# Sixth x-tile slot borrowed from a weight-piece buffer for the first part of the token loop, and w2 pieces read as contiguous columns

A Trainium2 kernel in raw Bass for eight cores, reviewed for correctness before it was run.

## The reference

~~~python
import numpy as np
import jax
import jax.numpy as jnp
def _softmax(x, axis=-1):
    return jax.nn.softmax(x, axis=axis)
def _gelu(x):
    return jax.nn.gelu(x, approximate=True)
def _silu(x):
    return jax.nn.silu(x)
def _sigmoid(x):
    return jax.nn.sigmoid(x)
def _layernorm(x, axis=-1, eps=1e-5):
    m = jnp.mean(x, axis=axis, keepdims=True)
    v = jnp.var(x, axis=axis, keepdims=True)
    return (x - m) / jnp.sqrt(v + eps)
def _scatter_add(tgt, idx, src, axis=0):
    return tgt.at[idx].add(src)
def _segment_sum(src, seg, n):
    return jax.ops.segment_sum(src, seg, n)
kernel_name = 'mk_sandwich_d1_jaxref_1024_9a4362'
def setup_inputs(seed: int = 0):
    np.random.seed(seed)
    _w = jnp.asarray
    def _L0_attn_setup():
        import jax, jax.numpy as jnp
        import numpy as np
        D = 1024
        H = 16
        DK = D // H
        CHUNK = 64
        EPS = 1e-05
        def _layernorm_noaffine(k):
            mu = jnp.mean(k, axis=-1, keepdims=True)
            var = jnp.mean((k - mu) ** 2, axis=-1, keepdims=True)
            return (k - mu) / jnp.sqrt(var + EPS)
        def _linear_attn(x, W_qkv, W_o):
            B, L, Dm = x.shape
            qkv = (x @ W_qkv).reshape(B, L, 3, H, DK)
            q, k, v = (qkv[:, :, 0], qkv[:, :, 1], qkv[:, :, 2])
            k = _layernorm_noaffine(k)
            nC = L // CHUNK
            to_chunks = lambda t: t.reshape(B, nC, CHUNK, H, DK).transpose(1, 0, 2, 3, 4)
            qc, kc, vc = (to_chunks(q), to_chunks(k), to_chunks(v))
            causal = jnp.tril(jnp.ones((CHUNK, CHUNK), dtype=bool))
            def step(S, chunk):
                q_c, k_c, v_c = chunk
                inter = jnp.einsum('bhde,bthe->bthd', S, q_c)
                scores = jnp.einsum('bthd,bshd->bhts', q_c, k_c)
                scores = jnp.where(causal, scores, 0.0)
                intra = jnp.einsum('bhts,bshd->bthd', scores, v_c)
                S = S + jnp.einsum('bthd,bthe->bhde', v_c, k_c)
                return (S, inter + intra)
            S0 = jnp.zeros((B, H, DK, DK), dtype=x.dtype)
            _, ys = jax.lax.scan(step, S0, (qc, kc, vc))
            y = ys.transpose(1, 0, 2, 3, 4).reshape(B, L, Dm)
            return y @ W_o
        key = jax.random.key(seed)
        k1, k2, k3 = jax.random.split(key, 3)
        x = jax.random.normal(k1, (4, 4096, D), dtype=jnp.float32)
        W_qkv = jax.random.normal(k2, (D, 3 * D), dtype=jnp.float32) * 0.02
        W_o = jax.random.normal(k3, (D, D), dtype=jnp.float32) * 0.02
        return {'x': x, 'W_qkv': W_qkv, 'W_o': W_o}
    _L0_attn_in = _L0_attn_setup()
    def _L0_ffn_setup():
        import jax, jax.numpy as jnp
        import numpy as np
        EPS = 1e-05
        def act_quant(x):
            scale = 127.0 / jnp.clip(jnp.max(jnp.abs(x), axis=-1, keepdims=True), EPS, None)
            xq = jnp.clip(jnp.round(x * scale), -128.0, 127.0)
            return (xq, scale)
        def weight_quant(w):
            scale = 1.0 / jnp.clip(jnp.mean(jnp.abs(w)), EPS, None)
            wq = jnp.clip(jnp.round(w * scale), -1.0, 1.0)
            return (wq, scale)
        def qlinear(x, w, b):
            xq, sx = act_quant(x)
            wq, sw = weight_quant(w)
            y = jnp.einsum('bsd,hd->bsh', xq, wq) / (sx * sw)
            return y + b
        def layernorm(x, gamma, beta):
            mu = jnp.mean(x, axis=-1, keepdims=True)
            var = jnp.mean(jnp.square(x - mu), axis=-1, keepdims=True)
            return (x - mu) * jax.lax.rsqrt(var + EPS) * gamma + beta
        key = jax.random.key(seed)
        ks = jax.random.split(key, 6)
        dim, hidden = (1024, 4096)
        B, S = (4, 2048)
        x = jax.random.normal(ks[0], (B, S, dim), dtype=jnp.float32)
        w1 = jax.random.normal(ks[1], (hidden, dim), dtype=jnp.float32) * (1.0 / np.sqrt(dim))
        b1 = jnp.zeros((hidden,), dtype=jnp.float32)
        w2 = jax.random.normal(ks[2], (dim, hidden), dtype=jnp.float32) * (1.0 / np.sqrt(hidden))
        b2 = jnp.zeros((dim,), dtype=jnp.float32)
        gamma = jnp.ones((dim,), dtype=jnp.float32)
        beta = jnp.zeros((dim,), dtype=jnp.float32)
        return {'x': x, 'w1': w1, 'b1': b1, 'w2': w2, 'b2': b2, 'gamma': gamma, 'beta': beta}
    _L0_ffn_in = _L0_ffn_setup()
    _d = {
        "L0_attn_x": _L0_attn_in["x"],
        "L0_attn_W_qkv": _L0_attn_in["W_qkv"],
        "L0_attn_W_o": _L0_attn_in["W_o"],
        "L0_ffn_w1": _L0_ffn_in["w1"],
        "L0_ffn_b1": _L0_ffn_in["b1"],
        "L0_ffn_w2": _L0_ffn_in["w2"],
        "L0_ffn_b2": _L0_ffn_in["b2"],
        "L0_ffn_gamma": _L0_ffn_in["gamma"],
        "L0_ffn_beta": _L0_ffn_in["beta"],
    }
    _x0 = _d["L0_attn_x"]
    _d["L0_attn_x"] = jax.random.normal(jax.random.fold_in(jax.random.key(seed), 1), (8, 4096, 1024), dtype=_x0.dtype)
    del _x0
    return _d
def reference(L0_attn_x, L0_attn_W_qkv, L0_attn_W_o, L0_ffn_w1, L0_ffn_b1, L0_ffn_w2, L0_ffn_b2, L0_ffn_gamma, L0_ffn_beta):
    def _L0_attn_ref(x, W_qkv, W_o):
        import jax, jax.numpy as jnp
        import numpy as np
        D = 1024
        H = 16
        DK = D // H
        CHUNK = 64
        EPS = 1e-05
        def _layernorm_noaffine(k):
            mu = jnp.mean(k, axis=-1, keepdims=True)
            var = jnp.mean((k - mu) ** 2, axis=-1, keepdims=True)
            return (k - mu) / jnp.sqrt(var + EPS)
        def _linear_attn(x, W_qkv, W_o):
            B, L, Dm = x.shape
            qkv = (x @ W_qkv).reshape(B, L, 3, H, DK)
            q, k, v = (qkv[:, :, 0], qkv[:, :, 1], qkv[:, :, 2])
            k = _layernorm_noaffine(k)
            nC = L // CHUNK
            to_chunks = lambda t: t.reshape(B, nC, CHUNK, H, DK).transpose(1, 0, 2, 3, 4)
            qc, kc, vc = (to_chunks(q), to_chunks(k), to_chunks(v))
            causal = jnp.tril(jnp.ones((CHUNK, CHUNK), dtype=bool))
            def step(S, chunk):
                q_c, k_c, v_c = chunk
                inter = jnp.einsum('bhde,bthe->bthd', S, q_c)
                scores = jnp.einsum('bthd,bshd->bhts', q_c, k_c)
                scores = jnp.where(causal, scores, 0.0)
                intra = jnp.einsum('bhts,bshd->bthd', scores, v_c)
                S = S + jnp.einsum('bthd,bthe->bhde', v_c, k_c)
                return (S, inter + intra)
            S0 = jnp.zeros((B, H, DK, DK), dtype=x.dtype)
            _, ys = jax.lax.scan(step, S0, (qc, kc, vc))
            y = ys.transpose(1, 0, 2, 3, 4).reshape(B, L, Dm)
            return y @ W_o
        return _linear_attn(x, W_qkv, W_o)
    def _L0_ffn_ref(x, w1, b1, w2, b2, gamma, beta):
        import jax, jax.numpy as jnp
        import numpy as np
        EPS = 1e-05
        def act_quant(x):
            scale = 127.0 / jnp.clip(jnp.max(jnp.abs(x), axis=-1, keepdims=True), EPS, None)
            xq = jnp.clip(jnp.round(x * scale), -128.0, 127.0)
            return (xq, scale)
        def weight_quant(w):
            scale = 1.0 / jnp.clip(jnp.mean(jnp.abs(w)), EPS, None)
            wq = jnp.clip(jnp.round(w * scale), -1.0, 1.0)
            return (wq, scale)
        def qlinear(x, w, b):
            xq, sx = act_quant(x)
            wq, sw = weight_quant(w)
            y = jnp.einsum('bsd,hd->bsh', xq, wq) / (sx * sw)
            return y + b
        def layernorm(x, gamma, beta):
            mu = jnp.mean(x, axis=-1, keepdims=True)
            var = jnp.mean(jnp.square(x - mu), axis=-1, keepdims=True)
            return (x - mu) * jax.lax.rsqrt(var + EPS) * gamma + beta
        h = layernorm(x, gamma, beta)
        h = qlinear(h, w1, b1)
        h = jax.nn.gelu(h, approximate=False)
        out = qlinear(h, w2, b2)
        return out
    x = L0_attn_x
    x = x + _layernorm(_L0_attn_ref(_layernorm(x, axis=-1), L0_attn_W_qkv, L0_attn_W_o), axis=-1)
    x = x + _layernorm(_L0_ffn_ref(_layernorm(x, axis=-1), L0_ffn_w1, L0_ffn_b1, L0_ffn_w2, L0_ffn_b2, L0_ffn_gamma, L0_ffn_beta), axis=-1)
    return x
~~~

## The kernel before

This version passed the check below.

Parts that the change does not touch are left out, as marked.

~~~python
import numpy as np
import contextlib
import concourse.bass as bass
import concourse.mybir as mybir
from concourse.bass_utils import run_bass_kernel_spmd
F32 = mybir.dt.float32
BF16 = mybir.dt.bfloat16
FP8 = mybir.dt.float8e4
I32 = mybir.dt.int32
AF = mybir.ActivationFunctionType
ALU = mybir.AluOpType
AX = mybir.AxisListType
M32 = 12582912.0
EPS = 1e-5
D = 1024
HID = 4096
NWP = 32
def build(NT=4096):
    T = NT // 128
    assert T == 32
    nc = bass.Bass("TRN2", target_bir_lowering=False)
    x_h = nc.dram_tensor("x", [NT, D], F32, kind="ExternalInput").ap()
    wqkv_h = nc.dram_tensor("w_qkv", [D, 3 * D], F32, kind="ExternalInput").ap()
    wo_h = nc.dram_tensor("w_o", [D, D], F32, kind="ExternalInput").ap()
    w1_h = nc.dram_tensor("w1", [HID, D], F32, kind="ExternalInput").ap()
    b1_h = nc.dram_tensor("b1", [1, HID], F32, kind="ExternalInput").ap()
    w2_h = nc.dram_tensor("w2", [D, HID], F32, kind="ExternalInput").ap()
    b2_h = nc.dram_tensor("b2", [1, D], F32, kind="ExternalInput").ap()
    gamma_h = nc.dram_tensor("gamma", [1, D], F32, kind="ExternalInput").ap()
    beta_h = nc.dram_tensor("beta", [1, D], F32, kind="ExternalInput").ap()
    out_h = nc.dram_tensor("out", [NT, D], F32, kind="ExternalOutput").ap()
    x1_h = nc.dram_tensor("x1s", [NT, D], F32, kind="Internal").ap()
    es = contextlib.ExitStack()
    SB_BYTES = 212768
    arena = es.enter_context(nc.sbuf_tensor("arena", [128, SB_BYTES // 4], F32))
    base = (nc.sbuf_base - SB_BYTES + 31) // 32 * 32
    def at(name, off, shape, dt):
        return nc.alloc_sbuf_tensor_at(name, [128] + shape, dt, offset=base + off).ap()
    O_WQA = 0
    O_WQB = O_WQA + 8192
    O_WK = O_WQB + 8192
    O_WV = O_WK + 16384
    O_WO = O_WV + 16384
    O_W1 = O_WO + 16384
    O_W2 = O_W1 + 32768
    O_X = O_W2 + 32768
    O_H1T = O_X + 20480
    O_H1F = O_H1T + 2048
    O_KT = O_H1F + 8192
    O_KF = O_KT + 4096
    O_QFA = O_KF + 4096
    O_QFB = O_QFA + 4096
    O_V = O_QFB + 2048
    O_Y = O_V + 2048
    O_SBD = O_Y + 2048
    O_SC = O_SBD + 2048
    O_KSQ = O_SC + 4096
    O_JUNK = O_KSQ + 4096
    O_PC = O_JUNK + 1024
    O_LT = O_PC + 8192
    O_WQT = O_LT + 4096
    O_MASK = O_WQT + 4096
    O_ONES = O_MASK + 256
    O_B1R = O_ONES + 512
    O_ID = O_B1R + 2048
    O_ST = O_ID + 256
    assert O_ST + 1600 <= SB_BYTES
    wq = at("wq", O_WQA, [8, 1024], BF16)
    wk = at("wk", O_WK, [8, 1024], BF16)
# ... lines 70 to 73 left out
    w2p = at("w2p", O_W2, [8, 16, 128], BF16)
    w2q = w2p.bitcast(FP8).rearrange("p c b (n e) -> p c b n e", e=2)
    kst = at("kst", O_W1, [8, 1024], F32)
    wost = at("wost", O_W2, [8, 1024], F32)
    xs = at("xs", O_X, [5, 1024], F32)
    h1t = [at("h1t0", O_H1T, [1024], BF16), at("h1t1", O_KF + 2048, [1024], BF16)]
    h1f = at("h1f", O_H1F, [2, 8, 2, 128], BF16)
# ... lines 81 to 89 left out
    junk = at("junk", O_JUNK, [512], BF16)
    pc = at("pc", O_PC, [2, 1024], F32)
    pc1 = at("pc1", O_W1, [8, 1024], F32)
    pc2 = at("pc2", O_W2, [8, 1024], F32)
# ... lines 94 to 116 left out
    def cols(n):
        a = _sc[0]
        _sc[0] += n
        assert _sc[0] <= 400
        return st[:, a:a + n]
    epsv, eps2v = cols(1), cols(1)
    bn1, mv1, sd1, r1, nb1 = cols(12), cols(4), cols(2), cols(2), cols(2)
# ... lines 124 to 133 left out
    def c1(ap, i):
        return ap[:, i:i + 1]
    PP = [es.enter_context(nc.psum_tensor(f"pp{i}", [128, 1024], F32)) for i in range(3)]
    PZ = es.enter_context(nc.psum_tensor("pz", [128, 1024], F32))
    PM = PZ[:, 0:512]
    PSS = PZ[:, 512:1024]
    def nK(t):
        return 0 if t == 0 else 3 + 7 * (t - 1) + t % 2
    def nQ(i):
        return 1 if i < 0 else 3 + 7 * i + i % 2
    def nV(t):
        return 2 if t == 0 else 3 + 7 * (t - 1) + 4
    def nSC(t, g):
        return 3 + 7 * t + 2 + g
    def nY(t):
        return 3 + 7 * t + 5
    def nWO(t):
        return 3 + 7 * t + 6
    def nF(t, s):
        if t == 0:
            return 3 + 7 * (T - 1) + (0, 1, 4, 7)[s]
        return 3 + 7 * T + 1 + 4 * (t - 1) + s
    def pair(n):
        return PP[n % 3]
    def half(n, h):
        return PP[n % 3][:, h * 512:(h + 1) * 512]
    def sem(name):
        return es.enter_context(nc.semaphore(name))
    s_fr = [sem(f"pair_emptied{i}") for i in range(3)]
    def emptied(n, h=1):
        return 2 * (n // 3) + 1 + h
    def before(n, h=1):
        return 2 * (n // 3) - 1 + h
    s_xld = [sem(f"x_loaded{i}") for i in range(5)]
    s_xst = [sem(f"x1_stored{i}") for i in range(5)]
    s_ost = [sem(f"out_stored{i}") for i in range(5)]
    s_kld = [sem(f"wk_loaded{i}") for i in range(8)]
    s_old = [sem(f"wo_loaded{i}") for i in range(8)]
    s_qld, s_vld = sem("wq_loaded"), sem("wv_loaded")
    s_kc, s_oc = sem("wk_centred"), sem("wo_centred")
    s_b1 = sem("b1_loaded")
    s_b1s = sem("b1_split")
    s_b1r = sem("b1_rows")
    s_cst, s_iota, s_S0 = sem("constants"), sem("iota"), sem("state_zero")
    s_bn1, s_sd1, s_r1, s_h1 = sem("ln1_stats"), sem("ln1_sd"), sem("ln1_r"), sem("h1")
    s_sd2, s_bn3, s_sd3 = sem("ln2_sd"), sem("ln3_stats"), sem("ln3_sd")
    s_ksq, s_ksr, s_ksd = sem("k_squares"), sem("k_sums"), sem("k_sd")
    s_h1tp = [sem(f"h1_transposed{i}") for i in range(2)]
    s_ktr, s_kf = sem("pe_k_turned"), sem("k_turned_out")
    s_K, s_Q, s_V = sem("pe_k"), sem("pe_q"), sem("pe_v")
    s_sc, s_Y, s_upd, s_wo = sem("pe_scores"), sem("pe_y"), sem("pe_state"), sem("pe_wo")
    s_S = sem("state_out")
    s_pl = [sem(f"piece_loaded{i}") for i in range(18)]
    s_abs, s_vabs = sem("piece_summed"), sem("piece_summed_by_dve")
    s_lt, s_q = sem("piece_lt"), sem("piece_quantized")
    s_wtp = [sem(f"piece_transposed{i}") for i in range(4)]
    s_tot, s_mm, s_th = sem("w_total"), sem("pe_w_mean"), sem("w_threshold")
    s_gbl = [sem(f"affine_loaded{i}") for i in range(3)]
    s_xq1 = sem("xq1")
    s_xq1tp = [sem(f"xq1_transposed{i}") for i in range(2)]
    s_f1, s_f2 = sem("pe_ffn1"), sem("pe_ffn2")
    s_xq2 = sem("xq2")
    s_xq2tp = [sem(f"xq2_transposed{i}") for i in range(4)]
    s_z, s_bn5, s_sd5, s_r5, s_zn, s_out = (sem("z_out"), sem("ln5_stats"), sem("ln5_sd"),
                                            sem("ln5_r"), sem("zn"), sem("out_ready"))
    gap, hold = 12, (7, 5)
    order = []
    for k in range(2):
        rest = list(range(hold[k], NWP))
        order.append(rest[:-hold[k]])
        for j, o in zip(range(hold[k]), rest[-hold[k]:]):
            order[k] += [j, o]
    line = [("sum", 0, j) for j in order[0]] + [("sum", 1, j) for j in order[1][:gap]]
    for j in range(NWP - gap):
        line += [("sum", 1, order[1][gap + j]), ("quant", 0, j)]
    line += [("quant", 0, j) for j in range(NWP - gap, NWP)]
    line += [("quant", 1, j) for j in range(NWP)]
    first, last = 1, T - 1
    def cost(p):
        if p[0] == "sum":
            return 1.0
        return 1.6 if p[1] == 0 or p[2] < 24 else 2.4
    share = sum(cost(p) for p in line) / (last - first + 1)
    plan = [[] for _ in range(T)]
    spent, i = 0.0, first
    for p in line:
        while i < last and spent >= share * (i - first + 1):
            i += 1
        plan[i].append(p)
        spent += cost(p)
    last_sum = [max(i for i in range(T) if any(p[:2] == ("sum", k) for p in plan[i]))
                for k in range(2)]
    assert all(p[0] == "sum" or last_sum[p[1]] + 2 <= i for i in range(T) for p in plan[i])
    pieces = [p for row in plan for p in row]
    assert len(pieces) == 4 * NWP
    place = {p: q for q, p in enumerate(pieces)}
    def on_dve(p):
        return p[0] == "sum" and (p[2] < hold[p[1]]
                                  or place[p] < NWP + gap and place[p] % 4 == 1)
    nsum = [sum(1 for p in pieces[:q] if p[0] == "sum" and not on_dve(p))
            for q in range(len(pieces) + 1)]
    nvsum = [sum(1 for p in pieces[:q] if on_dve(p)) for q in range(len(pieces) + 1)]
    nqua = [sum(1 for p in pieces[:q] if p[0] == "quant") for q in range(len(pieces) + 1)]
    bufs = ([pc[:, k] for k in range(2)] + [pc1[:, k] for k in range(8)]
            + [pc2[:, k] for k in range(8)])
    covered = ([4 * NWP] * 2 + [place[("quant", 0, 4 * k)] for k in range(8)]
               + [place[("quant", 1, 4 * k)] for k in range(8)])
    held = [-1] * 10 + [8] * 8
    count = [0] * 18
    loads, where, prior = [], {}, {}
    for p in pieces:
        if p[0] == "quant" and p[2] < hold[p[1]]:
            where[p] = where[("sum", p[1], p[2])]
            continue
        stays = p[0] == "sum" and p[2] < hold[p[1]]
        end = place[("quant", p[1], p[2])] if stays else place[p]
        own = range(2 + 8 * p[1], 10 + 8 * p[1]) if stays else range(18)
        z = min((b for b in own if end < covered[b]), key=lambda b: held[b])
        count[z] += 1
        where[p] = (z, 16 * count[z])
        prior[p] = (held[z], count[z] > 1)
        held[z] = end
        loads.append(p)
    def piece_buf(p):
        return bufs[where[p][0]], s_pl[where[p][0]], where[p][1]
    def sums_under(k, z):
        under = [place[p] for p in pieces
                 if p[0] == "sum" and not on_dve(p) and where[p][0] == 2 + 8 * k + z // 4]
        return nsum[max(under)] + 1 if under else 0
    def q_of(t, j):
        return qfa[:, (t // 2) % 2, j, t % 2, :] if j < 4 else qfb[:, j - 4, t % 2, :]
    def slot(k):
        return xs[:, k % 5]
    def loaded(k):
        return 16 * (k // 5 + 1)
    def piece_src(p):
        j = p[2]
        if p[1] == 0:
            return w1_h[j * 128:(j + 1) * 128, :]
        return (w2_h[(j // 4) * 128:(j // 4 + 1) * 128, :]
                .rearrange("p (e b n) -> p e b n", e=2, b=4)[:, :, j % 4, :])
    es.enter_context(nc.Block())
    def pe_program(PE):
        def proj(u, n, wt, sem_done, halves=(0, 1)):
            hf = h1f[:, (u // 2) % 2, :, u % 2, :]
            for h in halves:
                if before(n, h) > 0:
                    PE.wait_ge(s_fr[n % 3], before(n, h))
                for kk in range(8):
                    if n == 0 and h == 0:
                        PE.wait_ge(s_kc, kk + 1)
                    mi = PE.matmul(half(n, h), lhsT=hf[:, kk, :],
                                   rhs=wt[:, kk, h * 512:(h + 1) * 512],
                                   start=(kk == 0), stop=(kk == 7))
                mi.then_inc(sem_done, 1)
        def q_half(i):
            n = nQ(i)
            p, m0 = (i + 1) // 2, 4 * (1 - i % 2)
            hf = h1f[:, p % 2].rearrange("p k a n -> p k (a n)")
            if i < 0:
                PE.wait_ge(s_qld, 16)
            for r in range(2):
                PE.wait_ge(s_h1tp[r], 16 * (p + 1))
            for h in range(2):
                if before(n, h) > 0:
                    PE.wait_ge(s_fr[n % 3], before(n, h))
                for m in range(2 * h, 2 * h + 2):
                    for kk in range(8):
# ... lines 302 to 326 left out
        def attend(t):
            n = nY(t)
            PE.wait_ge(s_fr[n % 3], before(n))
            if t == 0:
                PE.wait_ge(s_S0, 1)
            else:
                PE.wait_ge(s_S, 2 * t)
            for j in range(8):
# ... lines 335 to 347 left out
        def state(t):
            for h in range(16):
                par, j = h % 2, h // 2
                mi = PE.matmul(PSS[par * 64:par * 64 + 64, j * 64:(j + 1) * 64],
                               lhsT=kt[:, t % 2, h * 64:(h + 1) * 64],
                               rhs=vt[:, h * 64:(h + 1) * 64],
                               start=(t == 0 and h < 2), stop=True,
                               tile_position=(0, par * 64), skip_group_check=True)
            mi.then_inc(s_upd, 1)
        def out_proj(t):
            n = nWO(t)
            PE.wait_ge(s_fr[nY(t) % 3], emptied(nY(t)))
            for h in range(2):
                PE.wait_ge(s_fr[n % 3], before(n, h))
                for kk in range(8):
                    if t == 0 and h == 0:
                        PE.wait_ge(s_oc, kk + 1)
                    mi = PE.matmul(half(n, h), lhsT=yf[:, kk, :],
# ... lines 366 to 372 left out
            for s in slabs:
                n = nF(t, s)
                PE.wait_ge(s_fr[n % 3], before(n))
                for h in range(2):
                    b = 2 * s + h
                    g = b % 4
                    PE.matmul(half(n, h), lhsT=xf[32 * g:32 * g + 4, 8, :],
                              rhs=b1r[32 * g:32 * g + 4, (b // 4) * 512:(b // 4) * 512 + 512],
                              start=True, stop=False, tile_position=(32 * g, 0),
                              skip_group_check=True)
            for s in slabs:
                n = nF(t, s)
                for h in range(2):
                    c0 = (2 * s + h) * 512
                    for kk in range(8):
                        mi = PE.matmul(half(n, h), lhsT=xf[:, kk, :],
                                       rhs=w1q[:, c0 // 128:c0 // 128 + 4, kk % 4, :, kk // 4],
                                       start=False, stop=(kk == 7), skip_group_check=True)
                mi.then_inc(s_f1, 1)
        def ffn2(t):
            for h in range(2):
                if t >= 1:
                    PE.wait_ge(s_z, 2 * (t - 1) + h + 1)
                for kk in range(32):
                    if h == 0 and kk % 8 == 0:
                        PE.wait_ge(s_xq2tp[kk // 8], 16 * (t + 1))
                    mi = PE.matmul(PZ[:, h * 512:(h + 1) * 512], lhsT=xq2f[:, t % 2, kk, :],
                                   rhs=w2q[:, 4 * h:4 * h + 4, kk % 16, :, kk // 16],
                                   start=(kk == 0), stop=(kk == 31))
                mi.then_inc(s_f2, 1)
        PE.wait_ge(s_cst, 1)
        for i in range(-1, T):
            t, u = i, i + 1
            if u < T and i % 2 == 0:
                q_half(i)
            if u < T:
                PE.wait_ge(s_h1tp[u % 2], 16 * (u // 2 + 1))
                proj(u, nK(u), wk, s_K)
            else:
                for k in range(4):
                    PE.wait_ge(s_wtp[k], 16 * NWP // 4)
                PE.wait_ge(s_b1r, 16 * 16)
                ffn1(0, [0])
            if u < T and i % 2:
                q_half(i)
            if u == T:
                ffn1(0, [1])
            if t >= 0:
                PE.wait_ge(s_kf, 2 * t + 2)
                g = t - t % 2
                PE.wait_ge(s_fr[nQ(g - 1) % 3], emptied(nQ(g - 1)))
                PE.wait_ge(s_fr[nQ(g) % 3], emptied(nQ(g)))
                scores(t, 0)
                scores(t, 1)
            if u < T:
                if u == 0:
                    PE.wait_ge(s_vld, 16)
                proj(u, nV(u), wv, s_V, (0,))
            else:
                ffn1(0, [2])
            if t >= 0:
                attend(t)
                if t < T - 1:
                    state(t)
            for k in range(2):
                if t == last_sum[k] + 1:
                    PE.wait_ge(s_tot, k + 1)
                    PE.wait_ge(s_kf, 2 * u)
                    PE.matmul(PM[:, k:k + 1], lhsT=ones[:], rhs=c1(tot, k), start=True,
                              stop=True, skip_group_check=True).then_inc(s_mm, 1)
                    PE.wait_ge(s_th, k + 1)
            if u < T:
                turn_k(u, 0)
                proj(u, nV(u), wv, s_V, (1,))
                turn_k(u, 1)
            if t >= 0:
                out_proj(t)
        ffn1(0, [3])
        for t in range(T):
            if t + 1 < T:
                ffn1(t + 1, [0, 1])
                ffn1(t + 1, [2, 3])
            if t == 0:
                for k in range(4):
                    PE.wait_ge(s_wtp[k], 16 * 2 * NWP // 4)
            ffn2(t)
    def dve_program(V):
        def ln1(t):
            xb = slot(t)
            V.wait_ge(s_xld[t % 5], loaded(t))
            V.bn_stats(out=bn1[:, 0:6], in_=xb[:, 0:512])
            V.bn_stats(out=bn1[:, 6:12], in_=xb[:, 512:1024])
            V.drain()
            V.bn_aggr(out=mv1[:, 2 * (t % 2):2 * (t % 2) + 2], in_=bn1[:]).then_inc(s_bn1, 1)
        def ln1_r(t):
            p = t % 2
            V.wait_ge(s_sd1, t + 1)
            V.reciprocal(out=c1(r1, p), in_=c1(sd1, p))
            V.drain()
            V.tensor_scalar(out=c1(nb1, p), in0=c1(mv1, 2 * p), scalar1=c1(r1, p),
                            scalar2=-1.0, op0=ALU.mult, op1=ALU.mult).then_inc(s_r1, 1)
        def x1(t):
            n = nWO(t)
            xb = slot(t)
            V.wait_ge(s_sd2, t + 1)
            V.reciprocal(out=r2, in_=c1(sd2, t % 2))
            V.drain()
            for h in range(2):
                V.scalar_tensor_tensor(out=xb[:, h * 512:(h + 1) * 512], in0=half(n, h),
                                       scalar=r2, in1=xb[:, h * 512:(h + 1) * 512],
                                       op0=ALU.mult, op1=ALU.add).then_inc(s_fr[n % 3], 1)
        def ln3(t):
            xb = slot(t)
            V.drain()
            V.bn_stats(out=bn3[:, 0:6], in_=xb[:, 0:512])
            V.bn_stats(out=bn3[:, 6:12], in_=xb[:, 512:1024])
            V.drain()
            V.bn_aggr(out=mv3[:, 2 * t:2 * t + 2], in_=bn3[:]).then_inc(s_bn3, 1)
        def masks(t):
            if t >= 1:
# ... lines 493 to 515 left out
        def piece_vsum(p):
            buf, s_ld, landed = piece_buf(p)
            V.wait_ge(s_ld, landed)
            V.tensor_reduce(out=c1((acc1, acc2)[p[1]], p[2]), in_=buf, axis=AX.X, op=ALU.add,
                            apply_absolute_value=True).then_inc(s_vabs, 1)
        def quant_piece(p):
            j = nqua[place[p]]
            V.wait_ge(s_lt, j + 1)
            if j >= 4:
# ... lines 525 to 527 left out
                                   scalar=c1(th, p[1]),
                                   in1=lt[:, j % 2].rearrange("p (e n) -> p e n", e=2),
                                   op0=ALU.is_gt, op1=ALU.subtract,
                                   saturate=False).then_inc(s_q, 1)
        def take_piece(p):
            if p[0] == "sum":
                piece_vsum(p)
            else:
                quant_piece(p)
        def w_total(k):
            V.wait_ge(s_abs, nsum[max(place[("sum", k, j)] for j in range(NWP)) + 1])
            V.drain()
            V.tensor_reduce(out=c1(tot, k), in_=(acc1, acc2)[k], axis=AX.X,
                            op=ALU.add).then_inc(s_tot, 1)
        def w_threshold(k):
            V.wait_ge(s_mm, k + 1)
            V.tensor_scalar(out=c1(wm, k), in0=PM[:, k:k + 1], scalar1=1.0 / (D * HID),
                            scalar2=EPS, op0=ALU.mult, op1=ALU.max)
            V.drain()
            V.tensor_scalar(out=c1(wms, k), in0=c1(wm, k), scalar1=1.0 / 127.0,
                            scalar2=None, op0=ALU.mult)
            V.tensor_scalar(out=c1(th, k), in0=c1(wm, k), scalar1=0.5, scalar2=None,
                            op0=ALU.mult)
            V.tensor_scalar(out=c1(nth, k), in0=c1(wm, k), scalar1=-0.5, scalar2=None,
                            op0=ALU.mult)
            V.drain().then_inc(s_th, 1)
        def front_a(t):
            V.wait_ge(s_xld[(T + t) % 5], loaded(T + t))
            if t == 0:
                V.wait_ge(s_gbl[0], 16)
                V.wait_ge(s_gbl[1], 16)
            if t < 2:
                V.memset(xq1t[t][:, 1024:1152], 0.0)
            V.scalar_tensor_tensor(out=h4[:], in0=slot(T + t), scalar=c1(mv3, 2 * t),
                                   in1=gam[:], op0=ALU.subtract, op1=ALU.mult)
            V.drain()
            V.scalar_tensor_tensor(out=h4[:], in0=h4[:], scalar=c1(c3, t), in1=bet[:],
                                   op0=ALU.mult, op1=ALU.add)
        def front_b(t):
            p = t % 2
            V.drain()
            V.tensor_reduce(out=am1, in_=h4[:], axis=AX.X, op=ALU.max,
                            apply_absolute_value=True)
            V.drain()
            V.tensor_scalar(out=am1, in0=am1, scalar1=EPS, scalar2=None, op0=ALU.max)
            V.drain()
            V.reciprocal(out=s1, in_=am1)
            V.tensor_scalar(out=c1(dq1, p), in0=am1, scalar1=c1(wms, 0), scalar2=None,
                            op0=ALU.mult)
            V.drain()
            V.tensor_scalar(out=s1, in0=s1, scalar1=127.0, scalar2=None, op0=ALU.mult)
            V.reciprocal(out=ss1, in_=c1(dq1, p))
            V.drain()
            V.tensor_scalar(out=h4[:], in0=h4[:], scalar1=s1, scalar2=M32,
                            op0=ALU.mult, op1=ALU.add)
# ... lines 583 to 640 left out
        def final(t):
            V.wait_ge(s_zn, t + 1)
            V.tensor_tensor(out=slot(T + t), in0=zb[:, t % 2], in1=slot(T + t),
                            op=ALU.add).then_inc(s_out, 1)
        def wo_centred(chunks):
# ... lines 646 to 683 left out
        for i in range(-1, T + 1):
# ... lines 685 to 691 left out
            for k in range(2):
                if t == last_sum[k] + 1:
                    w_total(k)
            now = [p for p in plan[t] if p[0] == "quant" or on_dve(p)] if 0 <= t < T else []
            for p in now[:1]:
                take_piece(p)
            if 0 <= t < T:
# ... lines 699 to 709 left out
            if 0 <= t - 1 < T:
                V.wait_ge(s_sd3, t)
                V.reciprocal(out=c1(c3, t - 1), in_=c1(sd3, (t - 1) % 2))
            for p in now[1:2]:
                take_piece(p)
            if u < T:
# ... lines 716 to 718 left out
            if t == T - 2:
                front_a(0)
                front_b(0)
            for p in now[2:]:
                take_piece(p)
            if t == T - 1:
# ... lines 725 to 749 left out
    def act_program(A):
# ... lines 751 to 755 left out
        def h1(t):
            A.wait_ge(s_r1, t + 1)
            if t >= 2:
                A.wait_ge(s_h1tp[t % 2], 16 * (t // 2))
            A.activation(out=h1t[t % 2][:], in_=slot(t), func=AF.Identity,
                         scale=c1(r1, t % 2), bias=c1(nb1, t % 2)).then_inc(s_h1, 1)
        def ln2_sd(t):
# ... lines 763 to 772 left out
        def ln3_sd(t):
            A.wait_ge(s_bn3, t + 1)
            A.activation(out=c1(sd3, t % 2), in_=c1(mv3, 2 * t + 1), func=AF.Sqrt,
                         scale=1.0 + EPS, bias=eps2v).then_inc(s_sd3, 1)
# ... lines 777 to 791 left out
        def q_out(i):
            n = nQ(i)
            dst = qfb if i % 2 == 0 else qfa[:, ((i + 1) // 2) % 2]
            for h in range(2):
                A.wait_ge(s_Q, 2 * (i + 1) + h + 1)
# ... lines 797 to 823 left out
        def piece_sum(p):
            buf, s_ld, landed = piece_buf(p)
            A.wait_ge(s_ld, landed)
            A.activation(out=buf, in_=buf, func=AF.Abs,
                         accum_out=c1((acc1, acc2)[p[1]], p[2])).then_inc(s_abs, 1)
        def gelu(t, s):
# ... lines 830 to 849 left out
        for i in range(-1, T):
# ... lines 851 to 855 left out
            if f < T:
                h1(f)
            if u < T and i % 2 == 0:
                q_out(i)
            if t == T - 2:
# ... lines 861 to 864 left out
            if u < T:
                k_out(u)
                k_square(u)
            else:
                gelu(0, 0)
            if t >= 1:
                ln3_sd(t - 1)
            if u < T and i % 2:
                q_out(i)
            if u == T:
                gelu(0, 1)
            now = [p for p in plan[t] if p[0] == "sum" and not on_dve(p)] if t >= 0 else []
            for p in now[:1]:
                piece_sum(p)
            if t >= 0:
                y_out(t)
            if u < T:
                kf_out(u, 0)
            if u < T:
                k_sd(u)
            if 0 <= t < T - 1:
                state_out(t)
            if u < T:
                kf_out(u, 1)
            for p in now[1:]:
                piece_sum(p)
            if u == T:
                gelu(0, 2)
        ln2_sd(T - 1)
        ln3_sd(T - 1)
        gelu(0, 3)
        for t in range(T + 1):
            if t >= 1:
                ln5_sd(t - 1)
            if t + 1 < T:
                gelu(t + 1, 0)
            if t >= 1:
                zn(t - 1)
            if t + 1 < T:
                for s in range(1, 4):
                    gelu(t + 1, s)
    def sp_program(SP):
        def rows(ap, t):
            return ap[t * 128:(t + 1) * 128, :]
        def h1_tp(t):
            SP.wait_ge(s_h1, t + 1)
            if t >= 4:
                SP.wait_ge(s_V, 4 * (t // 2) - 4)
            SP.dma_start_transpose(out=h1f[:, (t // 2) % 2, :, t % 2, :], in_=h1t[t % 2][:]
                                   ).then_inc(s_h1tp[t % 2], 16)
        def piece_tp(p):
            j = nqua[place[p]]
            SP.wait_ge(s_q, j + 1)
            if p[2] % 4 == 0 and sums_under(p[1], p[2]) > 0:
                SP.wait_ge(s_abs, sums_under(p[1], p[2]))
            if p[1] == 0:
                SP.dma_start_transpose(out=w1p[:, p[2]],
                                       in_=wqtp[:, j % 4]).then_inc(s_wtp[j % 4], 16)
            else:
                c, b = p[2] // 4, p[2] % 4
                SP.dma_start_transpose(out=w2p[:, c, 4 * b:4 * b + 4, :],
                                       in_=wqtp[:, j % 4]).then_inc(s_wtp[j % 4], 16)
        for t in range(2):
            SP.dma_start(out=xs[:, t], in_=rows(x_h, t)).then_inc(s_xld[t], 16)
        for kk in range(8):
            SP.dma_start(out=kst[:, kk],
                         in_=wqkv_h[kk * 128:(kk + 1) * 128, 1024:2048]).then_inc(s_kld[kk], 16)
        for t in range(2):
            h1_tp(t)
        SP.wait_ge(s_cst, 1)
        for g in range(4):
            SP.dma_start(out=b1w[32 * g:32 * g + 1].rearrange("p (c n) -> p c n", c=2),
                         in_=b1_h.rearrange("o (c g n) -> o c g n", c=2, g=4)[:, :, g, :]
                         ).then_inc(s_b1, 16)
        for t in range(2, 4):
            SP.dma_start(out=xs[:, t], in_=rows(x_h, t)).then_inc(s_xld[t], 16)
        SP.wait_ge(s_b1s, 1)
        for g in range(4):
            for r in range(4):
                SP.dma_start(out=b1r[32 * g + r:32 * g + r + 1],
                             in_=(b1hi, b1hi, b1lo, b1lo)[r][32 * g:32 * g + 1]
                             ).then_inc(s_b1r, 16)
        for i in range(-1, T):
            t, u, f = i, i + 1, i + 3
            if t >= 1:
                n = nWO(t - 1)
                SP.wait_ge(s_fr[n % 3], emptied(n))
                SP.dma_start(out=rows(x1_h, t - 1), in_=slot(t - 1)
                             ).then_inc(s_xst[(t - 1) % 5], 16)
            if f < T:
                h1_tp(f)
            if t >= 0:
                k = t + 4
                if t >= 1:
                    SP.wait_ge(s_xst[(t - 1) % 5], loaded(t - 1))
                    SP.wait_ge(s_bn3, t)
                SP.dma_start(out=slot(k), in_=rows(x_h, k) if k < T else rows(x1_h, k - T)
                             ).then_inc(s_xld[k % 5], 16)
            now = [p for p in plan[t] if p[0] == "quant"] if t >= 0 else []
            for p in now[:1]:
                piece_tp(p)
            for p in now[1:]:
                piece_tp(p)
            if t >= T - 2:
                SP.wait_ge(s_xq1, t - (T - 2) + 1)
                SP.dma_start_transpose(out=xq1f[t % 2], in_=xq1t[t % 2]
                                       ).then_inc(s_xq1tp[t % 2], 16)
        n = nWO(T - 1)
        SP.wait_ge(s_fr[n % 3], emptied(n))
        SP.dma_start(out=rows(x1_h, T - 1), in_=slot(T - 1)).then_inc(s_xst[(T - 1) % 5], 16)
        SP.wait_ge(s_xst[(T - 1) % 5], loaded(T - 1))
        SP.wait_ge(s_bn3, T)
        SP.dma_start(out=slot(T + 4), in_=rows(x1_h, 4)).then_inc(s_xld[(T + 4) % 5], 16)
        for s in range(4):
            SP.wait_ge(s_xq2, s + 1)
            SP.dma_start_transpose(out=xq2f[:, 0, 8 * s:8 * s + 8, :],
                                   in_=xq2t[:, s * 1024:(s + 1) * 1024]
                                   ).then_inc(s_xq2tp[s], 16)
        for t in range(T + 1):
            f, v = t + 2, t + 1
            if f < T:
                SP.wait_ge(s_xq1, f + 1)
                SP.wait_ge(s_f1, 4 * (f - 1))
                SP.dma_start_transpose(out=xq1f[f % 2], in_=xq1t[f % 2]
                                       ).then_inc(s_xq1tp[f % 2], 16)
            if t >= 1:
                SP.wait_ge(s_out, t)
                SP.dma_start(out=rows(out_h, t - 1), in_=slot(T + t - 1)
                             ).then_inc(s_ost[(t - 1) % 5], 16)
                if t + 4 < T:
                    SP.wait_ge(s_ost[(t - 1) % 5], loaded(t - 1))
                    SP.dma_start(out=slot(T + t + 4), in_=rows(x1_h, t + 4)
                                 ).then_inc(s_xld[(T + t + 4) % 5], 16)
            if v < T:
                for s in range(4):
                    SP.wait_ge(s_xq2, 4 * v + s + 1)
                    if v >= 2:
                        SP.wait_ge(s_f2, 2 * (v - 1))
                    SP.dma_start_transpose(out=xq2f[:, v % 2, 8 * s:8 * s + 8, :],
                                           in_=xq2t[:, s * 1024:(s + 1) * 1024]
                                           ).then_inc(s_xq2tp[s], 16)
        for t in range(T - 5, T):
            SP.wait_ge(s_ost[t % 5], loaded(t))
            SP.wait_ge(s_xst[t % 5], loaded(t))
    def pool_program(GP):
        GP.iota(out=iid[:], pattern=[[1, 128]], base=0, channel_multiplier=-1)
        GP.drain().then_inc(s_iota, 1)
        wsrc = wqkv_h.rearrange("(c p) n -> p c n", p=128)
        GP.wait_ge(s_kld[5], 16)
        GP.dma_start(out=wq, in_=wsrc[:, :, 0:1024]).then_inc(s_qld, 16)
        GP.dma_start(out=wv, in_=wsrc[:, :, 2048:3072]).then_inc(s_vld, 16)
        for kk in range(8):
            GP.dma_start(out=wost[:, kk], in_=wo_h[kk * 128:(kk + 1) * 128, :]
                         ).then_inc(s_old[kk], 16)
        def below(p):
            j = nqua[place[p]]
            GP.wait_ge(s_th, p[1] + 1)
            buf, s_ld, landed = piece_buf(p)
            GP.wait_ge(s_ld, landed)
            if j >= 2:
                GP.wait_ge(s_q, j - 1)
            GP.tensor_scalar(out=lt[:, j % 2], in0=buf, scalar1=c1(nth, p[1]),
                             scalar2=None, op0=ALU.is_lt).then_inc(s_lt, 1)
        def load(n):
            p = loads[n]
            buf, s_ld, _ = piece_buf(p)
            if n >= 4:
                GP.wait_ge(piece_buf(loads[n - 4])[1], piece_buf(loads[n - 4])[2])
            o, used = prior[p]
            if not used and where[p][0] >= 10:
                GP.wait_ge(s_oc, 8)
            if used and pieces[o][0] == "quant":
                GP.wait_ge(s_q, nqua[o] + 1)
            if used and on_dve(pieces[o]):
                GP.wait_ge(s_vabs, nvsum[o] + 1)
            if used and pieces[o][0] == "sum" and not on_dve(pieces[o]):
                GP.wait_ge(s_abs, nsum[o] + 1)
            if p[1] == 1:
                buf = buf.rearrange("p (e n) -> p e n", e=2)
            GP.dma_start(out=buf, in_=piece_src(p)).then_inc(s_ld, 16)
        GP.wait_ge(s_kc, 8)
        n = 0
        for q, p in enumerate(pieces):
            while n < len(loads) and prior[loads[n]][0] <= q - 2:
                load(n)
                n += 1
            if p[0] == "quant":
                below(p)
        assert n == len(loads)
        GP.wait_ge(s_wo, 2 * T)
        GP.dma_start(out=b2b[:], in_=b2_h.partition_broadcast(128)).then_inc(s_gbl[2], 16)
    pe_program(nc.tensor)
    dve_program(nc.vector)
    act_program(nc.scalar)
    sp_program(nc.sync)
    pool_program(nc.gpsimd)
    es.close()
    return nc
def kernel(L0_attn_x, L0_attn_W_qkv, L0_attn_W_o, L0_ffn_w1, L0_ffn_b1,
           L0_ffn_w2, L0_ffn_b2, L0_ffn_gamma, L0_ffn_beta):
    x = np.ascontiguousarray(np.asarray(L0_attn_x, dtype=np.float32))
    B, L, Dm = x.shape
    nc = build(NT=L)
    common = {
        "w_qkv": np.ascontiguousarray(L0_attn_W_qkv, dtype=np.float32),
        "w_o": np.ascontiguousarray(L0_attn_W_o, dtype=np.float32),
# ... lines 1071 to 1077 left out
    in_maps = [{"x": np.ascontiguousarray(x[b]), **common} for b in range(B)]
    res = run_bass_kernel_spmd(nc, in_maps, core_ids=list(range(B)))
    return np.stack([res.results[b]["out"] for b in range(B)], axis=0)
~~~

## The change

The attention loop gets one more tile of x in flight: piece buffer `pc[:, 1]` serves as a sixth slot for tiles 5, 11, 17 and 23, then returns to the weight-piece loader. Slot numbers, load counts and hand-over partners come from tables (`slot_no`, `load_of`, `taken_from`) instead of `k % 5`. SP can then issue its x reload later in the trip, behind the first two weight transposes, so they no longer wait for the x1 store. The w2 pieces are now 1024 contiguous columns each, with the FFN2 weight index adjusted to match.

~~~diff
--- before.py
+++ after.py
@@ -163,10 +163,10 @@
     def emptied(n, h=1):
         return 2 * (n // 3) + 1 + h
     def before(n, h=1):
         return 2 * (n // 3) - 1 + h
-    s_xld = [sem(f"x_loaded{i}") for i in range(5)]
-    s_xst = [sem(f"x1_stored{i}") for i in range(5)]
+    s_xld = [sem(f"x_loaded{i}") for i in range(6)]
+    s_xst = [sem(f"x1_stored{i}") for i in range(6)]
     s_ost = [sem(f"out_stored{i}") for i in range(5)]
     s_kld = [sem(f"wk_loaded{i}") for i in range(8)]
     s_old = [sem(f"wo_loaded{i}") for i in range(8)]
     s_qld, s_vld = sem("wq_loaded"), sem("wv_loaded")
@@ -195,8 +195,30 @@
     s_xq2 = sem("xq2")
     s_xq2tp = [sem(f"xq2_transposed{i}") for i in range(4)]
     s_z, s_bn5, s_sd5, s_r5, s_zn, s_out = (sem("z_out"), sem("ln5_stats"), sem("ln5_sd"),
                                             sem("ln5_r"), sem("zn"), sem("out_ready"))
+    LEFT = 23
+    slots = [xs[:, k] for k in range(5)] + [pc[:, 1]]
+    slot_no, load_of, taken_from = list(range(6)), [0] * 6, [-1] * 6
+    oldest = 0
+    while len(slot_no) < 2 * T:
+        if oldest == LEFT:
+            assert slot_no[LEFT] == 5
+            oldest += 1
+        slot_no.append(slot_no[oldest])
+        load_of.append(0)
+        taken_from.append(oldest)
+        oldest += 1
+    for k in range(2 * T):
+        load_of[k] = sum(1 for j in range(k + 1) if slot_no[j] == slot_no[k])
+    def slot(k):
+        return slots[slot_no[k]]
+    def loaded(k):
+        return s_xld[slot_no[k]], 16 * load_of[k]
+    def x1_stored(t):
+        return s_xst[slot_no[t]], 16 * load_of[t]
+    def out_stored(t):
+        return s_ost[t % 5], 16 * (t // 5 + 1)
     gap, hold = 12, (7, 5)
     order = []
     for k in range(2):
         rest = list(range(hold[k], NWP))
@@ -238,8 +260,9 @@
             + [pc2[:, k] for k in range(8)])
     covered = ([4 * NWP] * 2 + [place[("quant", 0, 4 * k)] for k in range(8)]
                + [place[("quant", 1, 4 * k)] for k in range(8)])
     held = [-1] * 10 + [8] * 8
+    held[1] = place[plan[LEFT + 1][0]]
     count = [0] * 18
     loads, where, prior = [], {}, {}
     for p in pieces:
         if p[0] == "quant" and p[2] < hold[p[1]]:
@@ -261,18 +284,13 @@
                  if p[0] == "sum" and not on_dve(p) and where[p][0] == 2 + 8 * k + z // 4]
         return nsum[max(under)] + 1 if under else 0
     def q_of(t, j):
         return qfa[:, (t // 2) % 2, j, t % 2, :] if j < 4 else qfb[:, j - 4, t % 2, :]
-    def slot(k):
-        return xs[:, k % 5]
-    def loaded(k):
-        return 16 * (k // 5 + 1)
     def piece_src(p):
         j = p[2]
         if p[1] == 0:
             return w1_h[j * 128:(j + 1) * 128, :]
-        return (w2_h[(j // 4) * 128:(j // 4 + 1) * 128, :]
-                .rearrange("p (e b n) -> p e b n", e=2, b=4)[:, :, j % 4, :])
+        return w2_h[(j // 4) * 128:(j // 4 + 1) * 128, (j % 4) * 1024:(j % 4 + 1) * 1024]
     es.enter_context(nc.Block())
     def pe_program(PE):
         def proj(u, n, wt, sem_done, halves=(0, 1)):
             hf = h1f[:, (u // 2) % 2, :, u % 2, :]
@@ -396,9 +414,9 @@
                 for kk in range(32):
                     if h == 0 and kk % 8 == 0:
                         PE.wait_ge(s_xq2tp[kk // 8], 16 * (t + 1))
                     mi = PE.matmul(PZ[:, h * 512:(h + 1) * 512], lhsT=xq2f[:, t % 2, kk, :],
-                                   rhs=w2q[:, 4 * h:4 * h + 4, kk % 16, :, kk // 16],
+                                   rhs=w2q[:, 4 * h:4 * h + 4, 4 * (kk // 8) + kk % 4, :, kk // 4 % 2],
                                    start=(kk == 0), stop=(kk == 31))
                 mi.then_inc(s_f2, 1)
         PE.wait_ge(s_cst, 1)
         for i in range(-1, T):
@@ -458,9 +476,9 @@
             ffn2(t)
     def dve_program(V):
         def ln1(t):
             xb = slot(t)
-            V.wait_ge(s_xld[t % 5], loaded(t))
+            V.wait_ge(*loaded(t))
             V.bn_stats(out=bn1[:, 0:6], in_=xb[:, 0:512])
             V.bn_stats(out=bn1[:, 6:12], in_=xb[:, 512:1024])
             V.drain()
             V.bn_aggr(out=mv1[:, 2 * (t % 2):2 * (t % 2) + 2], in_=bn1[:]).then_inc(s_bn1, 1)
@@ -551,9 +569,9 @@
             V.tensor_scalar(out=c1(nth, k), in0=c1(wm, k), scalar1=-0.5, scalar2=None,
                             op0=ALU.mult)
             V.drain().then_inc(s_th, 1)
         def front_a(t):
-            V.wait_ge(s_xld[(T + t) % 5], loaded(T + t))
+            V.wait_ge(*loaded(T + t))
             if t == 0:
                 V.wait_ge(s_gbl[0], 16)
                 V.wait_ge(s_gbl[1], 16)
             if t < 2:
@@ -905,8 +923,15 @@
                     gelu(t + 1, s)
     def sp_program(SP):
         def rows(ap, t):
             return ap[t * 128:(t + 1) * 128, :]
+        def x_load(t):
+            SP.wait_ge(*x1_stored(t))
+            SP.wait_ge(s_bn3, t + 1)
+            for k in range(2 * T):
+                if taken_from[k] == t:
+                    SP.dma_start(out=slot(k), in_=rows(x_h, k) if k < T else rows(x1_h, k - T)
+                                 ).then_inc(loaded(k)[0], 16)
         def h1_tp(t):
             SP.wait_ge(s_h1, t + 1)
             if t >= 4:
                 SP.wait_ge(s_V, 4 * (t // 2) - 4)
@@ -924,9 +949,9 @@
                 c, b = p[2] // 4, p[2] % 4
                 SP.dma_start_transpose(out=w2p[:, c, 4 * b:4 * b + 4, :],
                                        in_=wqtp[:, j % 4]).then_inc(s_wtp[j % 4], 16)
         for t in range(2):
-            SP.dma_start(out=xs[:, t], in_=rows(x_h, t)).then_inc(s_xld[t], 16)
+            SP.dma_start(out=slot(t), in_=rows(x_h, t)).then_inc(s_xld[t], 16)
         for kk in range(8):
             SP.dma_start(out=kst[:, kk],
                          in_=wqkv_h[kk * 128:(kk + 1) * 128, 1024:2048]).then_inc(s_kld[kk], 16)
         for t in range(2):
@@ -935,10 +960,10 @@
         for g in range(4):
             SP.dma_start(out=b1w[32 * g:32 * g + 1].rearrange("p (c n) -> p c n", c=2),
                          in_=b1_h.rearrange("o (c g n) -> o c g n", c=2, g=4)[:, :, g, :]
                          ).then_inc(s_b1, 16)
-        for t in range(2, 4):
-            SP.dma_start(out=xs[:, t], in_=rows(x_h, t)).then_inc(s_xld[t], 16)
+        for t in range(2, 6):
+            SP.dma_start(out=slot(t), in_=rows(x_h, t)).then_inc(s_xld[t], 16)
         SP.wait_ge(s_b1s, 1)
         for g in range(4):
             for r in range(4):
                 SP.dma_start(out=b1r[32 * g + r:32 * g + r + 1],
@@ -949,33 +974,28 @@
             if t >= 1:
                 n = nWO(t - 1)
                 SP.wait_ge(s_fr[n % 3], emptied(n))
                 SP.dma_start(out=rows(x1_h, t - 1), in_=slot(t - 1)
-                             ).then_inc(s_xst[(t - 1) % 5], 16)
+                             ).then_inc(x1_stored(t - 1)[0], 16)
             if f < T:
                 h1_tp(f)
-            if t >= 0:
-                k = t + 4
-                if t >= 1:
-                    SP.wait_ge(s_xst[(t - 1) % 5], loaded(t - 1))
-                    SP.wait_ge(s_bn3, t)
-                SP.dma_start(out=slot(k), in_=rows(x_h, k) if k < T else rows(x1_h, k - T)
-                             ).then_inc(s_xld[k % 5], 16)
             now = [p for p in plan[t] if p[0] == "quant"] if t >= 0 else []
             for p in now[:1]:
                 piece_tp(p)
-            for p in now[1:]:
+            for p in now[1:2]:
+                piece_tp(p)
+            if t >= 1:
+                x_load(t - 1)
+            for p in now[2:]:
                 piece_tp(p)
             if t >= T - 2:
                 SP.wait_ge(s_xq1, t - (T - 2) + 1)
                 SP.dma_start_transpose(out=xq1f[t % 2], in_=xq1t[t % 2]
                                        ).then_inc(s_xq1tp[t % 2], 16)
         n = nWO(T - 1)
         SP.wait_ge(s_fr[n % 3], emptied(n))
-        SP.dma_start(out=rows(x1_h, T - 1), in_=slot(T - 1)).then_inc(s_xst[(T - 1) % 5], 16)
-        SP.wait_ge(s_xst[(T - 1) % 5], loaded(T - 1))
-        SP.wait_ge(s_bn3, T)
-        SP.dma_start(out=slot(T + 4), in_=rows(x1_h, 4)).then_inc(s_xld[(T + 4) % 5], 16)
+        SP.dma_start(out=rows(x1_h, T - 1), in_=slot(T - 1)).then_inc(x1_stored(T - 1)[0], 16)
+        x_load(T - 1)
         for s in range(4):
             SP.wait_ge(s_xq2, s + 1)
             SP.dma_start_transpose(out=xq2f[:, 0, 8 * s:8 * s + 8, :],
                                    in_=xq2t[:, s * 1024:(s + 1) * 1024]
@@ -989,13 +1009,14 @@
                                        ).then_inc(s_xq1tp[f % 2], 16)
             if t >= 1:
                 SP.wait_ge(s_out, t)
                 SP.dma_start(out=rows(out_h, t - 1), in_=slot(T + t - 1)
-                             ).then_inc(s_ost[(t - 1) % 5], 16)
+                             ).then_inc(out_stored(t - 1)[0], 16)
                 if t + 4 < T:
-                    SP.wait_ge(s_ost[(t - 1) % 5], loaded(t - 1))
+                    assert taken_from[T + t + 4] == T + t - 1
+                    SP.wait_ge(*out_stored(t - 1))
                     SP.dma_start(out=slot(T + t + 4), in_=rows(x1_h, t + 4)
-                                 ).then_inc(s_xld[(T + t + 4) % 5], 16)
+                                 ).then_inc(loaded(T + t + 4)[0], 16)
             if v < T:
                 for s in range(4):
                     SP.wait_ge(s_xq2, 4 * v + s + 1)
                     if v >= 2:
@@ -1003,10 +1024,10 @@
                     SP.dma_start_transpose(out=xq2f[:, v % 2, 8 * s:8 * s + 8, :],
                                            in_=xq2t[:, s * 1024:(s + 1) * 1024]
                                            ).then_inc(s_xq2tp[s], 16)
         for t in range(T - 5, T):
-            SP.wait_ge(s_ost[t % 5], loaded(t))
-            SP.wait_ge(s_xst[t % 5], loaded(t))
+            SP.wait_ge(*out_stored(t))
+            SP.wait_ge(*x1_stored(t))
     def pool_program(GP):
         GP.iota(out=iid[:], pattern=[[1, 128]], base=0, channel_multiplier=-1)
         GP.drain().then_inc(s_iota, 1)
         wsrc = wqkv_h.rearrange("(c p) n -> p c n", p=128)
@@ -1032,16 +1053,16 @@
                 GP.wait_ge(piece_buf(loads[n - 4])[1], piece_buf(loads[n - 4])[2])
             o, used = prior[p]
             if not used and where[p][0] >= 10:
                 GP.wait_ge(s_oc, 8)
+            if not used and where[p][0] == 1:
+                GP.wait_ge(*x1_stored(LEFT))
             if used and pieces[o][0] == "quant":
                 GP.wait_ge(s_q, nqua[o] + 1)
             if used and on_dve(pieces[o]):
                 GP.wait_ge(s_vabs, nvsum[o] + 1)
             if used and pieces[o][0] == "sum" and not on_dve(pieces[o]):
                 GP.wait_ge(s_abs, nsum[o] + 1)
-            if p[1] == 1:
-                buf = buf.rearrange("p (e n) -> p e n", e=2)
             GP.dma_start(out=buf, in_=piece_src(p)).then_inc(s_ld, 16)
         GP.wait_ge(s_kc, 8)
         n = 0
         for q, p in enumerate(pieces):
~~~

## The check

The check is the build for the chip, then a run in the instruction-level simulator with its race detector on. The run must end, and the outputs must be finite and agree with the reference within bounds. The ways it can end:

A. it passes
B. a data race: two accesses to the same memory (SBUF, PSUM or DRAM) that nothing orders, a PSUM bank conflict among them
C. a semaphore race: a wait that different increments can meet, or an increment or clear that is not ordered with a wait and can change what the wait sees
D. deadlock or hang: instructions wait on each other for ever, whether the build finds the cycle, the simulator stops, or the run times out
E. NaN or inf turns up in an output or on the way
F. wrong values: finite, but they differ from the reference by more than the check allows
G. a read of memory that was never written or still holds another tile's data, or an access out of bounds
H. the build refuses the kernel: no space, an operand or instruction that the hardware rules do not allow, or a check of the builder such as low-precision accumulation
I. the chip stops the program with an error

## The review, before the run

**Slot tables.** For k up to 28, `slot_no[k] = k % 6`. `slot_no[23]` is 5, so the assert holds and 23 is skipped. From k = 29 on, each tile takes the slot of k − 5, cycling 0..4. `taken_from[T+t+4] == T+t-1` holds. Slot 5 is loaded four times, for k = 5, 11, 17 and 23.

**Load and store semaphores.** `s_xld` and `s_xst` count per slot, and each reload follows a wait on the previous tile's store. `x1_stored(t)` uses `load_of[t]`, which equals the number of stores in that slot. `s_ost` keeps its old five-way count. No wait can be met by a wrong increment.

**DRAM x1.** `x_load(t)` waits for every store, t = 23 included, before any later load reads that row. Safe.

**w2 layout.** Piece (c, b) now holds columns b·1024 + e·512 + blk·128 + partition, so kk = 8b + 4e + blk. The index `4 * (kk // 8) + kk % 4, :, kk // 4 % 2` is its exact inverse. The plain `[128, 1024]` load matches the source shape. Safe.

**Piece plan.** Total cost is 172.8 and share is 5.574. `plan[23]` is places 101–104, `plan[24]` is 105–107 and `plan[25]` is 108–111, so `held[1]` = 105. Following the allocator, buffer 1 is first chosen for place 110, `("quant", 1, 14)`, with prior (105, False). Every later load has a prior at most place − 2, so `assert n == len(loads)` holds.

**Handing slot 5 back: the place that deserves the least trust.** Tile 23 in `pc[:, 1]` has these late accesses:
- `x1(23)` on DVE writes it and increments `s_fr`.
- The SP store reads it and increments `s_xst[5]`.
- `ln3(23)` on DVE reads it with two `bn_stats` after `x1(23)`, and reports through `s_bn3` = 24.

`x_load` respects both readers: `SP.wait_ge(*x1_stored(t))` and `SP.wait_ge(s_bn3, t + 1)`. The Pool load that takes the buffer over has only `GP.wait_ge(*x1_stored(LEFT))`.

A transitive order could still cover `ln3(23)`, so each route needs checking:
- The load of place 110 is issued at the top of q = 107. The last `below` before it is place 106, quant index 42, which waits `s_q >= 41`. That covers place 104, the last piece of DVE trip 23.
- `x1(t-1)` and `ln3(t-1)` belong to trip t. ACT runs `ln3_sd(t - 1)` there and DVE waits `s_sd3 >= t` there. So `ln3(23)` comes after that quantization.
- The branch that would wait for place 105 is skipped because `used` is False.
- The store was issued after `s_fr` reached `emptied(nWO(23))` = 114, an increment on `x1(23)` itself, before `ln3(23)`. SP's newest `s_bn3` wait by then is 23.
- The wait on `loads[n - 4]` concerns only Pool's own DMA.

Nothing therefore orders the `bn_stats` reads of `ln3(23)` before the DMA that writes w2 piece 14 into the same bytes. In time the reads probably finish first, because the store takes a DMA round trip. Values would then be right, but a detector that follows semaphores sees an unordered read and write.

**Start-up.** Tiles 4 and 5 now load before `s_b1s`. Slot 5 loads after `s_cst` but without `s_kc`, which formerly preceded every write to `pc`. An undisplayed startup alias of slot 4 or `pc[:, 1]` would also race; none is visible.

**Deadlock.** For t = 25..27, tile t + 4 is loaded after `piece_tp(now[1])`. If DVE ran `ln1(t + 4)` before its second piece of that trip, SP and DVE would wait on each other. Those lines are not shown. The SP order mirrors DVE's `now[1:2]` / `now[2:]` split, so this looks intended and safe. The wait on `x1_stored(23)` itself closes no cycle: below(105) and below(106) are already issued.

**Space.** There are two more semaphores, about 120 in all, and no new SBUF.

Chances: A 11%, B 77%, C 2%, D 6%, E 0.5%, F 1.5%, G 1%, H 0.5%, I 0.5%.

Forecast: B.

## The result

The version failed with a data race.

~~~text
RaceCondition: Single-core race (core 0)
WRITE(pc_65) without proper synchronization with prior op READ(pc_65) which is DVE instruction #559, but this WRITE is only synchronized with DVE instructions through #558. The current op is SDMA packets on SWDGE queue 0 (qPoolDynamic) engines 0,1,2,3,4,5,6,7,8,9,10,11,12,13,14,15 (#108 on engine 0).
Prior Instruction I-11371 : DVE BNStats out=[dt.float32@st_73_set+30:[[400, 128], [1, 6]]] in=[dt.float32@pc_65_set+1024:[[2048, 128], [1, 512]]] 
Current Instruction I-17392 :  PL DMACopy out=[dt.float32@pc_65_set+1024:[[2048, 128], [1, 1024]]] in=[dt.float32@w2_set+1574912:[[4096, 128], [1, 1024]]] queue=qPoolDynamic mode=Copy oob_is_err=True cce_op=AluOpType.bypass single_packet=False ant_dge_precooked=False  update:S[piece_loaded1]+=16
Prior Instruction Traceback:
  File
~~~

## The repair

A later version passed the same check. Against the failing version:

~~~diff
--- before.py
+++ after.py
@@ -1050,18 +1050,19 @@
             p = loads[n]
             buf, s_ld, _ = piece_buf(p)
             if n >= 4:
                 GP.wait_ge(piece_buf(loads[n - 4])[1], piece_buf(loads[n - 4])[2])
             o, used = prior[p]
             if not used and where[p][0] >= 10:
                 GP.wait_ge(s_oc, 8)
             if not used and where[p][0] == 1:
                 GP.wait_ge(*x1_stored(LEFT))
+                GP.wait_ge(s_bn3, LEFT + 1)
             if used and pieces[o][0] == "quant":
                 GP.wait_ge(s_q, nqua[o] + 1)
             if used and on_dve(pieces[o]):
                 GP.wait_ge(s_vabs, nvsum[o] + 1)
             if used and pieces[o][0] == "sum" and not on_dve(pieces[o]):
                 GP.wait_ge(s_abs, nsum[o] + 1)
             GP.dma_start(out=buf, in_=piece_src(p)).then_inc(s_ld, 16)
         GP.wait_ge(s_kc, 8)
         n = 0
~~~

## Why

**The fault.** `pc[:, 1]` is x slot 5 through tile 23 (`LEFT = 23`) and is then handed to the weight-piece loader. The Pool load that takes it over has one guard, `GP.wait_ge(*x1_stored(LEFT))`. That wait covers the store of tile 23, but not the statistics that DVE takes from the same bytes.

**Who touches the tile last.**
- `x1(23)` on DVE writes it in place, with `.then_inc(s_fr[n % 3], 1)` on each half.
- SP waits `SP.wait_ge(s_fr[n % 3], emptied(n))`, which is 114 for `nWO(23)` = 170. It then stores the tile, and the store increments the semaphore that Pool waits on.
- `ln3(23)` on DVE reads it with two `bn_stats` after `x1(23)`, and signals through `s_bn3`.

The store and `ln3(23)` both follow `x1(23)`, and neither waits for the other. A Pool wait on the store therefore proves that `x1(23)` is done and says nothing of `ln3(23)`.

**The message fits.**
- The prior read is a `BNStats` over 512 columns from element 1024 of `pc`, the first half of `pc[:, 1]`. Its output starts at column 30 of `st`. If the column counter `_sc`, whose start is not shown, begins at 0, `bn1` occupies columns 2 to 13, so this is not `ln1`; `ln3` is the other shown reader of a slot by `bn_stats`.
- The writing DMA reads w2 from element 1574912 = 384 · 4096 + 2048. That is row block 3, column 2048, so piece 3 · 4 + 2 = 14. Its semaphore is `piece_loaded1`, buffer 1.
- The DMA is ordered only "through #558", one instruction short of the read #559. That is what the path `x1` to `s_fr` to store to Pool would give.

**No other wait covers it.** `held[1]` is 105, so the load of place 110 is issued at the top of q = 107. The last `below` before it, place 106, waits for 41 quantizations, which reaches place 104, the last piece of trip 23. The branch that would wait on an earlier occupant is skipped, because `used` is False at the first use of the buffer. SP's newest wait on `s_bn3` before that store is the 23 in `x_load(22)`.

**The repair.** It adds `GP.wait_ge(s_bn3, LEFT + 1)`, that is 24. `s_bn3` is incremented once per tile, by the `bn_aggr` of `ln3`, after a drain that follows both `bn_stats`. A value of 24 means that both reads of tile 23 have ended. This puts a real order between reader and writer, so it cures the fault and does not merely silence the check. The older wait must stay, since the store also reads the tile. `x_load` already pairs the same two waits for slots reloaded by SP.

The repair changes nothing else. The slot tables, the contiguous w2 pieces with the new `ffn2` index, and the later place of `x_load` on SP stand unaltered in the version that passed.

**Not settled.** The traceback is cut off and the DVE trip body around `x1` and `ln3` is left out, so the exact identity of #558 is inferred. Whether the failing run's values would have been wrong is not shown.

## On a chip

It could do harm: if the DMA landed before the `bn_stats` had finished, the third layer norm of tile 23 could use statistics taken wholly or partly from w2 data, and nothing in the code shown would flag it. It is unlikely in practice, because the Trainium skill's page "DMA: Bandwidth & Descriptors" gives a DMA a fixed cost of about 2 µs, mostly completion, and Pool waits for the whole store before it issues the load. This rests on that page and on the code, with `ln3(23)` taken to follow `x1(23)` closely on DVE, where the trip body is not printed; no chip run is shown.

## The review in hindsight

The review was right, and named the same pair of accesses as the tool: the `bn_stats` of `ln3(23)` and the DMA of w2 piece 14 into `pc[:, 1]`. The deciding step was to list every late user of tile 23 and compare the two places that reuse a slot: `x_load` waits for the store and for `s_bn3`, while Pool "has only `GP.wait_ge(*x1_stored(LEFT))`".

It then tried to close the suspicion through indirect routes and showed with counts that each stops short: the quantization wait at 41, the skipped `used` branch, SP's `s_bn3` wait at 23, and the `s_fr` increment that sits on `x1(23)` itself. The last fits the tool's report of ordering that ends one instruction early. The start-up and deadlock worries it left open did not come true in the repaired version, which keeps those lines and passed.

## What to carry to other kernels

When a buffer passes from one use to another on a different engine, list every last reader of the old use and check that the new writer waits for each. A wait for a store proves that the store has ended and that the waits its issuer made before it were met; by itself it does not prove that a sibling reader of the same producer has ended. If one reuse path in the kernel waits on two semaphores and a new path for the same data waits on one, work out what covers the missing one. Look hard at first-use branches such as `if used`, because a buffer that is new to one table may still be in use under another.
